# A change to a kernel

A Trainium2 kernel in raw Bass. Each change is traced through the code before it is run; then its result is given, and at the end why.

## The inputs

From the reference program:

~~~python
kernel_name = 'mk_xattn_seq_d2_seqx_r2_52de28'
~~~

The reference program's inputs, by name, type and shape:

~~~text
x: float32 [8, 512, 512]
ctx_1024: float32 [8, 512, 512]
fside_Bx1xSxS2_0: float32 [8, 1, 512, 512]
mask_Bx1x1xS2_ik0: int32 [8, 1, 1, 512]
mask_1x1xSxS_ik0: int32 [1, 1, 512, 512]
L0_xattn_w_q: float32 [512, 1024]
L0_xattn_w_k: float32 [512, 1024]
L0_xattn_w_v: float32 [512, 1024]
L0_xattn_w_o: float32 [1024, 512]
L0_xattn_ln_g: float32 [512]
L0_xattn_ln_b: float32 [512]
L1_xattn_sa_wq: float32 [512, 512]
L1_xattn_sa_bq: float32 [512]
L1_xattn_sa_wk: float32 [512, 512]
L1_xattn_sa_bk: float32 [512]
L1_xattn_sa_wv: float32 [512, 512]
L1_xattn_sa_bv: float32 [512]
L1_xattn_sa_wo: float32 [512, 512]
L1_xattn_sa_bo: float32 [512]
L1_xattn_ca_wq: float32 [512, 512]
L1_xattn_ca_bq: float32 [512]
L1_xattn_ca_wk: float32 [512, 512]
L1_xattn_ca_bk: float32 [512]
L1_xattn_ca_wv: float32 [512, 512]
L1_xattn_ca_bv: float32 [512]
L1_xattn_ca_wo: float32 [512, 512]
L1_xattn_ca_bo: float32 [512]
L1_xattn_ff_w1: float32 [2048, 512]
L1_xattn_ff_b1: float32 [2048]
L1_xattn_ff_w2: float32 [512, 2048]
L1_xattn_ff_b2: float32 [512]
L1_xattn_ln1_g: float32 [512]
L1_xattn_ln1_b: float32 [512]
L1_xattn_ln2_g: float32 [512]
L1_xattn_ln2_b: float32 [512]
L1_xattn_ln3_g: float32 [512]
L1_xattn_ln3_b: float32 [512]
~~~

## The kernel

This version passes the check below. Parts that the changes do not touch are left out, as marked.

~~~python
from contextlib import ExitStack, contextmanager
B, S, D, FF = 8, 512, 512, 2048
P = 128
NT = S // P
KT = D // P
NF = FF // P
AD = 512
NG = AD // P
COL = {"SA": 0, "CA": 12, "FF": 24, "ZERO": 40}
NCOL = 40
CONSTS = 4
ROW = {"L0": 0, "SA": 1, "CA": 2, "FF": 3}
class Stage:
    def __init__(self, name, dk, block, src, res, dst, context, bias, norm, eps, rows, cols):
        self.name, self.dk, self.block = name, dk, block
        self.src, self.res, self.dst = src, res, dst
        self.context, self.bias, self.norm, self.eps = context, bias, norm, eps
        self.rows, self.cols = rows, cols
        self.heads = AD // dk
        self.per_group = P // dk
        self.steps = self.heads * NT
        self.scale = float(dk) ** -0.5
STAGES = [
    Stage("L0a", 64, 0, "x", "x", "half", True, "side", False, 0.0, None, "ZERO"),
    Stage("L0b", 64, 4, "x", "half", "x1", True, "side", True, 1e-6, "L0", "ZERO"),
    Stage("SA", 32, 8, "x1", "x1", "x2", False, "mask", True, 1e-5, "SA", "SA"),
    Stage("CA", 32, 12, "x2", "x2", "x3", True, None, True, 1e-5, "CA", "CA"),
# ... lines 28 to 40 stand in the diff
    "SIDE",
    "MAX",
    "PV",
    "HEAD_LO",
    "X_HI",
    "GROUP_HI",
    "GROUP_LO",
# ... lines 48 to 51 left out
    "RES",
    "STATS",
    "VAR",
    "NORM",
# ... lines 56 to 61 stand in the diff
def timetable(st):
    T, NH = st.steps, st.heads
    wide = st.dk == 64
    ev = []
    def add(slot, step, what=0):
        ev.append((slot, step, what))
    def job(name, slots, later=0):
        for part, slot in enumerate(slots):
            add(slot, "JOB", (name, part))
        if name[0] != "OUT":
            add(slots[-1] + 1 + later, "J_HI", name)
            add(slots[-1] + 2 + later, "J_LO", name)
    for s in range(T):
# ... lines 75 to 92 stand in the diff
    span = T // NG
    for g in range(NG):
        at = span * (g - 1) + (0 if wide else 8)
        job(("Q", g), [at, at, at + 1, at + 1])
        k_at = at + (1 if wide else 2)
        job(("K", g), [k_at, k_at, k_at + 1, k_at + 1])
    if wide:
# ... lines 100 to 108 left out
    for tt in range(NT):
# ... lines 110 to 119 left out
        step = 1 if wide else 2
# ... lines 121 to 136 left out
    return sorted(ev, key=lambda e: (e[0], STEPS.index(e[1])))
def body_steps(st, prev, nxt):
    T = st.steps
    ev = []
    for slot, step, what in timetable(st):
# ... lines 142 to 149 left out
class Tally:
    def __init__(self, sem, unit=1, credit=0):
        self.sem, self.unit, self.credit = sem, unit, credit
        self.n, self.per, self.turn, self.marks = 0, 0, None, {}
    def next(self):
        self.n += 1
        return self.n - 1
    def mark(self, name):
        self.marks[name] = self.n - 1
    def marked(self, name):
        return self.marks.get(name)
    def done(self, n):
        v = self.unit * (n + 1) + self.credit
        return v if self.turn is None else self.turn * (self.per * self.unit) + v
class RingTally(Tally):
    def __init__(self, sems, unit=16, credit=0):
        Tally.__init__(self, None, unit, credit)
        self.sems = sems
    def slot(self, n):
        return n % len(self.sems)
    def sem_of(self, n):
        return self.sems[n % len(self.sems)]
    def done(self, n):
        R = len(self.sems)
        v = self.unit * (n // R + 1) + self.credit
        return v if self.turn is None else self.turn * (self.per // R * self.unit) + v
# ... lines 176 to 184 left out
        t.turn = None
        t.n += per * (count - 1)
        t.marks = {k: v + per * (count - 1) for k, v in t.marks.items()}
def build(nc, x, ctx_t, side, key_mask, pair_mask, w, rows, cols, out):
# ... lines 189 to 192 left out
    BIG = 3.0e38
# ... lines 194 to 197 left out
    with ExitStack() as stack:
        def sb(name, shape, dt=F32):
            return stack.enter_context(nc.sbuf_tensor(name, shape, dt))
        def sem(name):
            return stack.enter_context(nc.semaphore(name))
        W = sb("W", [P, 8, KT, D], F32R)
        R = sb("R", [P, 8, KT, D], F32R)
        cT = R[:, 0:2]
        VAL = R[:, 2:4].rearrange("p a k n -> p (a k n)").rearrange("p (k n) -> p k n", k=NT)
        PT = [R[:, 4 + 2 * i:6 + 2 * i] for i in range(2)]
        xT = sb("xT", [P, 2, KT, S], F32R)
        RAW = sb("RAW", [P, 8, D])
        xs, cs = RAW[:, 0:2], RAW[:, 2:4]
        FB = RAW[:, 4:8]
# ... lines 212 to 225 stand in the diff
        VE = sb("VE", [P, NT])
        RD = sb("RD", [P, NT])
        CONST = sb("CONST", [P, 3])
        EPS = {1e-6: 1, 1e-5: 2}
        HF = PR
        HH, HL = QK[:, :], QS.rearrange("p r c n -> p (r c) n")[:, 0:4]
        psS = stack.enter_context(nc.psum_tensor("psS", [P, 2, 512], F32))
        psT = stack.enter_context(nc.psum_tensor("psT", [P, 3, 512], F32))
        psJ = stack.enter_context(nc.psum_tensor("psJ", [P, 2, 512], F32))
        psV = stack.enter_context(nc.psum_tensor("psV", [P, 512], F32))
        xs_full = [sem(f"xs_full{i}") for i in range(2)]
        ws_full = [sem(f"ws_full{i}") for i in range(8)]
        cs_full = [sem(f"cs_full{i}") for i in range(2)]
# ... lines 239 to 246 left out
        x_hi = sem("x_hi")
        w_hi = sem("w_hi")
        w_lo = sem("w_lo")
        cs_hi = sem("cs_hi")
        cs_lo = sem("cs_lo")
        s_full = sem("s_full")
# ... lines 253 to 259 stand in the diff
        t_evac = sem("t_evac")
        pv_full = sem("pv_full")
        pv_half = sem("pv_half")
        pv_evac = sem("pv_evac")
        o_hi = sem("o_hi")
        o_lo = sem("o_lo")
        j_full = sem("j_full")
        j_hi = sem("j_hi")
        j_evac = sem("j_evac")
        mask_ready = sem("mask_ready")
        side_ready = sem("side_ready")
        res_ready = sem("res_ready")
        mv_ready = sem("mv_ready")
        var_eps = sem("var_eps")
        rstd = sem("rstd")
# ... lines 275 to 287 left out
        qs_zero = sem("qs_zero")
        def w_part(b, part):
            return (W if b < 4 else R)[:, 2 * (b % 4) + part]
        def f32(ap):
# ... lines 292 to 303 stand in the diff
            half, pair, n = name[1], name[2], st.heads // 2
            v = VAL[:, 2 * pair:2 * pair + 2].rearrange("p t (h c) -> p t h c", c=2 * st.dk)
            return v[:, :, half * n:(half + 1) * n, part * st.dk:(part + 1) * st.dk]
        def projected(st, n):
            return psJ[:, n % 2].rearrange("p (t h c) -> p t h c", t=2, c=st.dk)
# ... lines 309 to 311 left out
        def stage_loop(eng, tal, st, names, run, before_drain=lambda st: None):
            per = counts(st)
            names = names + (["cs", "cs_hi", "cs_lo"] if st.context else [])
            names = names + (["mask", "mask_ready", "side", "side_ready"] if st.bias == "side" else [])
            names = names + (["mv", "var", "rstd", "gain", "y_sum", "y_done"] if st.norm else [])
            names = names + (["res"] if st.cols != "ZERO" else [])
            run(prologue(st), 0)
            run(body_steps(st, False, True), 0)
            with turns(eng, B - 2, [(tal[k], per[k]) for k in dict.fromkeys(names) if k in tal]) as r:
                run(body_steps(st, True, True), r + 1)
            run(body_steps(st, True, False), B - 1)
            before_drain(st)
            run(drain(st), B - 1)
        block = stack.enter_context(nc.Block())
        @block.sync
        def _(sp):
            tal = dict(xs=RingTally(xs_full), x_hi=Tally(x_hi, credit=2), cs=RingTally(cs_full),
                       cs_lo=Tally(cs_lo, credit=2), ws=RingTally(ws_full), w_lo=Tally(w_lo, credit=8),
# ... lines 330 to 333 left out
            sp.dma_start(COLS[:, 0:NCOL], cols).then_inc(rows_full, 16)
            def load_x(src, b, tt):
                n = tal["x_hi"].next()
                sp.wait_ge(x_hi, tal["x_hi"].done(n - 2))
                i = tal["xs"].next()
                sp.dma_start(xs[:, tal["xs"].slot(i)], dram[src][b, tt * P:(tt + 1) * P, :]).then_inc(
                    tal["xs"].sem_of(i), 16)
            def load_w(src):
# ... lines 342 to 344 left out
                sp.dma_start(RAW[:, tal["ws"].slot(i)], src).then_inc(tal["ws"].sem_of(i), 16)
            def load_c(st, b, tt):
                n = tal["cs_lo"].next()
                sp.wait_ge(cs_lo, tal["cs_lo"].done(n - 2))
                i = tal["cs"].next()
                sp.dma_start(cs[:, tal["cs"].slot(i)], ctx_t[b, tt * P:(tt + 1) * P, :]).then_inc(
                    tal["cs"].sem_of(i), 16)
            def load_res(res, b, tt):
                i = tal["y"].next()
                sp.wait_ge(y_stored[tt], tal["y"].done(i - NT))
                sp.dma_start(Y[:, tt], dram[res][b, tt * P:(tt + 1) * P, :]).then_inc(y_full[tt], 16)
# ... lines 356 to 362 left out
            def ahead(st):
                sp.wait_ge(x_hi, tal["x_hi"].done(tal["x_hi"].n - 1))
                if st.context:
                    sp.wait_ge(cs_lo, tal["cs_lo"].done(tal["cs_lo"].n - 1))
                sp.wait_ge(s_evac, tal["s"].done(tal["s"].n - 1))
# ... lines 368 to 381 left out
            for st in STAGES:
                new_stage(tal, st)
                begin(st.rows, st.cols != "ZERO", tiles(st.block, 4))
                if st.bias == "mask":
                    for qt in range(NT):
                        i = tal["side"].next()
                        sp.dma_start(FB[:, qt].bitcast(I32), pair_mask[0, 0, qt * P:(qt + 1) * P, :]).then_inc(
                            tal["side"].sem_of(i), 16)
                def run(steps, batch):
                    for step, k, off in steps:
# ... lines 392 to 402 left out
                        elif step == "LOAD_MASK":
                            last = tal["side_ready"].marked(NT - 1)
                            if last is not None:
                                sp.wait_ge(side_ready, tal["side_ready"].done(last))
                            sp.dma_start(ROWS[:, 0].bitcast(I32), key_mask[b, 0, 0:1, :].to_broadcast([P, S])).then_inc(
                                mask_full, 16)
                        elif step == "LOAD_SIDE":
                            i = tal["side"].next()
                            last = tal["s"].marked(st.steps - NT + k)
                            if last is not None:
                                sp.wait_ge(s_evac, tal["s"].done(last))
                            sp.dma_start(FB[:, k], side[b, 0, k * P:(k + 1) * P, :]).then_inc(tal["side"].sem_of(i), 16)
# ... lines 415 to 435 left out
            with turns(sp, B - 2, [(tal[k], NT) for k in ("xs", "x_hi", "y", "y_done")]) as r:
# ... lines 437 to 441 left out
            ff_stores(B - 1)
            for tt in range(NT):
                sp.wait_ge(y_stored[tt], tal["y"].done(tal["y"].n - NT + tt))
# ... lines 445 to 451 stand in the diff
            pe.wait_ge(qs_zero, 1)
            def three(dst, a, b, first=True, last=True):
                nc.tensor.matmul(dst, a[0], b[0], start=first, stop=False)
                nc.tensor.matmul(dst, a[0], b[1], start=False, stop=False)
                return nc.tensor.matmul(dst, a[1], b[0], start=False, stop=last)
            def parts(t, kt, cols):
                return [t[:, p, kt, cols] for p in range(2)]
            def w_parts(b, kt, cols):
                return [w_part(b, p)[:, kt, cols] for p in range(2)]
            def x_turn(tt, psum=psT, ring="t", evac=t_evac, full=t_full):
                i = tal["xs"].next()
                n = tal[ring].next()
                pe.wait_ge(tal["xs"].sem_of(i), tal["xs"].done(i))
                pe.wait_ge(evac, tal[ring].done(n - 2))
                for kt in range(KT):
                    mm = nc.tensor.transpose(psum[:, n % 2, kt * P:(kt + 1) * P],
                                             xs[:, tal["xs"].slot(i), kt * P:(kt + 1) * P], ID[:, :])
                mm.then_inc(full, 1)
            def weights(count):
                for _ in range(count):
                    n = tal["w_lo"].next()
                pe.wait_ge(w_lo, tal["w_lo"].done(n))
            for st in STAGES:
                dk = st.dk
# ... lines 476 to 481 stand in the diff
                    h, qt = divmod(k, NT)
                    n = tal["s"].next()
                    if qt == 0:
                        i = tal["stack"].next()
                        pe.wait_ge(stacked, tal["stack"].done(i))
                    pe.wait_ge(s_evac, tal["s"].done(n - 2))
                    tile = slice(qt * P, (qt + 1) * P)
                    q, kk, k_lo = (QS[:, h % 2, c] for c in range(3))
                    if dk == 64:
                        nc.tensor.matmul(psS[:, n % 2], q[:, tile], kk, start=True, stop=False)
                        mm = nc.tensor.matmul(psS[:, n % 2], q[:, tile], k_lo, start=False, stop=True)
# ... lines 493 to 512 stand in the diff
                        pe.wait_ge(t_evac, tal["t"].done(tal["t"].marked(("turned", NT * h + NT - 1))))
                        pe.wait_ge(pv_evac, tal["pv"].done(n - 1))
                    if h % (st.heads // 2) == 0 and kt % 2 == 0:
                        made = tal["j"].marked(("V", h // (st.heads // 2), kt // 2))
                        pe.wait_ge(j_evac, tal["j"].done(made))
                    for p in range(2):
                        mm = nc.tensor.matmul(psV[0:2 * dk], VAL[:, kt, 2 * dk * h:2 * dk * (h + 1)],
                                              PT[h % 2][:, p, kt, :], start=(kt == 0 and p == 0),
                                              stop=(kt == NT - 1 and p == 1))
                    if kt == NT - 1:
                        mm.then_inc(pv_full, 1)
                def job(name, part):
                    if part == 0:
                        n = tal["j"].next()
                        tal["j"].mark(name)
                        if name == ("Q", 0):
                            pe.wait_ge(j_evac, tal["j"].done(tal["j"].marked(("x", NT - 1))))
                        if name == ("K", 0) and st.context:
                            pe.wait_ge(cs_lo, tal["cs_lo"].done(tal["cs_lo"].marked(NT - 1)))
                        if name == ("OUT", 0):
                            pe.wait_ge(o_lo, tal["o_lo"].done(tal["o_lo"].marked(NG - 1)))
                        pe.wait_ge(j_evac, tal["j"].done(n - 2))
                    n = tal["j"].n - 1
                    kind, last = name[0], part == KT - 1
                    if kind in "QK":
                        cols = slice(name[1] * P, (name[1] + 1) * P)
                        data, b = (xT, 0) if kind == "Q" else (src, 1)
                        mm = three(psJ[:, n % 2], w_parts(b, part, cols), parts(data, part, slice(0, S)), part == 0, last)
                    elif kind == "OUT":
                        tile = slice(name[1] * P, (name[1] + 1) * P)
                        mm = three(psJ[:, n % 2], parts(OT, part, tile), w_parts(3, part, slice(0, D)), part == 0, last)
                    else:
                        half, which = AD // 2, part // 2
                        tile = slice((2 * name[2] + which) * P, (2 * name[2] + which + 1) * P)
                        for kt in (0, 1) if part % 2 == 0 else (2, 3):
                            mm = three(psJ[:, n % 2, which * half:(which + 1) * half], parts(src, kt, tile),
                                       w_parts(2, kt, slice(name[1] * half, (name[1] + 1) * half)), kt == 0, kt == KT - 1)
                    if last:
                        mm.then_inc(j_full, 1)
                def run(steps, batch):
                    for step, k, _ in steps:
                        if step == "SCORE":
# ... lines 555 to 560 stand in the diff
                        elif step == "PV":
                            values(*k)
                        elif step == "JOB":
                            job(*k)
                        elif step == "C_LO":
                            tal["cs_lo"].next()
                            tal["cs_lo"].mark(k)
# ... lines 568 to 574 stand in the diff
            def up(f, x_last):
                n = tal["u"].next()
                if f == 0:
                    pe.wait_ge(t_evac, tal["t"].done(x_last))
                pe.wait_ge(h_full, tal["u"].done(n - 2))
                for kt in range(KT):
                    mm = three(psS[:, n % 2], w_parts(f // 4, kt, slice((f % 4) * P, (f % 4 + 1) * P)),
                               parts(xT, kt, slice(0, S)), kt == 0, kt == KT - 1)
                mm.then_inc(u_full, 1)
            def down(f):
# ... lines 585 to 590 left out
                for tt in range(NT):
                    h = [t[:, n % 4, tt * P:(tt + 1) * P] for t in (HH, HL)]
                    mm = three(acc[tt], h, w_parts(4 + f // 4, f % 4, slice(0, D)), f == 0, f == NF - 1)
                mm.then_inc(h_used, 1)
# ... lines 595 to 605 left out
            for tt in range(NT):
                x_turn(tt)
            with turns(pe, B - 1, [(tal["xs"], NT), (tal["t"], NT), (tal["u"], NF), (tal["h"], NF), (tal["acc"], NT)]):
                ff(tal["t"].n - 1, True)
# ... lines 610 to 616 stand in the diff
            act.sem_inc(h_full, 2)
            act.wait_ge(const_ready, CONSTS)
            act.wait_ge(rows_full, 16)
            def split_hi(dst, src, which, done):
                i = tal[which].next()
                act.wait_ge(tal[which].sem_of(i), tal[which].done(i))
                nc.scalar.activation(dst, src[:, tal[which].slot(i)], ACT.Copy).then_inc(done, 1)
            def x_hi_part(tt, psum=psT, ring="t", full=t_full):
                n = tal[ring].next()
                act.wait_ge(full, tal[ring].done(n))
                nc.scalar.activation(xT[:, 0, :, tt * P:(tt + 1) * P],
                                     psum[:, n % 2].rearrange("p (k t) -> p k t", k=KT), ACT.Copy).then_inc(x_hi, 1)
            for st in STAGES:
                dk = st.dk
                last = tal["j"].marked(("OUT", NT - 1))
                new_stage(tal, st)
                for b in range(4):
                    if b == 3 and last is not None:
                        act.wait_ge(j_full, tal["j"].done(last))
                    for kt in range(KT):
                        split_hi(w_part(b, 0)[:, kt], RAW, "ws", w_hi)
                def projection_hi(name):
# ... lines 639 to 642 left out
                    if kind == "Q" and used is not None:
                        act.wait_ge(stacked, tal["stack"].done(used))
                    act.wait_ge(j_full, tal["j"].done(n))
                    if kind in "QK":
                        col = bias_col(st, kind, g)
                        nc.scalar.activation(QK[:, 2 * "QK".index(kind)], psJ[:, n % 2], ACT.Identity,
                                             bias=COLS[:, col:col + 1]).then_inc(j_hi, 1)
                    else:
                        nc.scalar.activation(value_part(st, name, 0), projected(st, n), ACT.Copy).then_inc(j_hi, 1)
                def head_lo(h):
                    g, j = divmod(h, st.per_group)
                    n = tal["pv"].next()
                    act.wait_ge(pv_full, tal["pv"].done(n))
                    if j == 0:
# ... lines 657 to 682 stand in the diff
                            split_hi(cT[:, 0, k], cs, "cs", cs_hi)
                        elif step == "HEAD_LO":
                            head_lo(k)
                        elif step == "HEAD_SUM":
                            tal["pv_evac"].next()
                        elif step == "GROUP_HI":
                            group_hi(k)
                        elif step == "J_HI":
                            projection_hi(k)
                        elif step == "OUT_SUM":
                            tal["j"].next()
                            tal["j"].mark(("OUT", k))
# ... lines 695 to 701 stand in the diff
                if b == 3:
                    act.wait_ge(j_full, tal["j"].done(last))
                for kt in range(KT):
                    split_hi(w_part(b, 0)[:, kt], RAW, "ws", w_hi)
            def relu(f):
# ... lines 707 to 710 left out
                nc.scalar.activation(HF[:, n % 4], psS[:, n % 2], ACT.Relu,
                                     bias=COLS[:, COL["FF"] + f:COL["FF"] + f + 1]).then_inc(h_full, 1)
# ... lines 713 to 717 left out
                for tt in range(NT):
                    x_hi_part(tt)
            for f in range(NF):
                relu(f)
# ... lines 722 to 728 stand in the diff
                       y_sum=Tally(y_sum), mask_ready=Tally(mask_ready), mv=Tally(mv_ready), gain=Tally(y_gain))
            nc.vector.memset(CONST[:, 0:1], -0.5).then_inc(const_ready, 1)
            nc.vector.memset(CONST[:, 1:2], 1e-6).then_inc(const_ready, 1)
            nc.vector.memset(CONST[:, 2:3], 1e-5).then_inc(const_ready, 1)
            nc.vector.memset(COLS[:, NCOL:NCOL + NG], 0.0).then_inc(const_ready, 1)
            dve.sem_inc(s_evac, 2)
            dve.sem_inc(t_evac, 2)
            dve.sem_inc(pv_evac, 1)
            dve.sem_inc(j_evac, 2)
            dve.sem_inc(o_lo, 1)
            dve.sem_inc(acc_evac, NT)
            dve.sem_inc(w_lo, 8)
            dve.sem_inc(cs_lo, 2)
# ... lines 742 to 744 left out
            def x_lo_part(tt, psum=psT, ring="t", evac=t_evac):
                n = tal[ring].next()
                i = tal["x_hi"].next()
                dve.wait_ge(x_hi, tal["x_hi"].done(i))
                hi, lo = (xT[:, p, :, tt * P:(tt + 1) * P] for p in range(2))
                nc.vector.tensor_tensor(lo, psum[:, n % 2].rearrange("p (k t) -> p k t", k=KT), f32(hi),
                                        ALU.subtract).then_inc(evac, 1)
            def split_lo(dst, hi, src, ring, which, split, done):
                n = tal[which].next()
                dve.wait_ge(split, tal[which].done(n))
                nc.vector.tensor_tensor(dst, src[:, n % ring], f32(hi), ALU.subtract).then_inc(done, 1)
# ... lines 756 to 762 left out
            def normalise(tt):
# ... lines 764 to 767 left out
                nc.vector.scalar_tensor_tensor(out=Y[:, tt], in0=Y[:, tt], scalar=MV[:, tt, 0:1], in1=ROWS[:, 1],
                                               op0=ALU.subtract, op1=ALU.mult).then_inc(y_gain, 1)
                dve.wait_ge(rstd, tal["rstd"].done(n))
                dve.wait_ge(y_gain, tal["gain"].done(i))
                nc.vector.scalar_tensor_tensor(out=Y[:, tt], in0=Y[:, tt], scalar=RD[:, tt:tt + 1], in1=ROWS[:, 2],
                                               op0=ALU.mult, op1=ALU.add).then_inc(y_done, 1)
            rows_seen = 16
            for st in STAGES:
                dk = st.dk
# ... lines 777 to 783 left out
                if st.bias == "mask":
                    for qt in range(NT):
                        i = tal["side"].next()
                        dve.wait_ge(side_full[qt], tal["side"].done(i))
                        nc.vector.tensor_scalar(FB[:, qt], FB[:, qt].bitcast(I32), 0.0, -FILL, ALU.is_equal,
                                                ALU.mult).then_inc(conv_done, 1)
                    dve.wait_ge(conv_done, NT)
                    gate()
                def largest(k):
                    n = tal["s"].next()
                    if st.bias == "side" and k < NT:
                        i = tal["side_ready"].marked(k)
                        dve.wait_ge(side_ready, tal["side_ready"].done(i))
                    dve.wait_ge(s_full, tal["s"].done(n))
# ... lines 798 to 807 stand in the diff
                    tal["j_own"].next()
                    i = tal["j_hi"].next()
                    kind, g = name[0], name[1]
                    dve.wait_ge(j_hi, tal["j_hi"].done(i))
                    if kind in "QK":
                        col, qk = bias_col(st, kind, g), 2 * "QK".index(kind)
                        nc.vector.scalar_tensor_tensor(
                            out=QK[:, qk + 1], in0=psJ[:, n % 2], scalar=COLS[:, col:col + 1], in1=f32(QK[:, qk]),
                            op0=ALU.add, op1=ALU.subtract).then_inc(j_evac, 1)
                    else:
                        nc.vector.tensor_tensor(value_part(st, name, 1), projected(st, n), f32(value_part(st, name, 0)),
                                                ALU.subtract).then_inc(j_evac, 1)
# ... lines 820 to 828 stand in the diff
                    dve.wait_ge(o_hi, tal["o_hi"].done(i))
                    nc.vector.scalar_tensor_tensor(
                        out=OT[:, 1, g], in0=OG[:, :], scalar=COLS[:, col:col + 1], in1=f32(OT[:, 0, g]),
                        op0=ALU.add, op1=ALU.subtract).then_inc(o_lo, 1)
                def out_sum(tt):
                    n = tal["j"].next()
                    tal["j_own"].next()
                    tal["j_own"].mark(tt)
                    i = tal["y"].next()
                    dve.wait_ge(j_full, tal["j"].done(n))
                    if st.cols != "ZERO":
                        m = tal["res"].next()
                        dve.wait_ge(res_ready, tal["res"].done(m))
                    else:
                        dve.wait_ge(y_full[tt], tal["y"].done(i))
                    nc.vector.tensor_tensor(Y[:, tt], psJ[:, n % 2], Y[:, tt], ALU.add).then_inc(j_evac, 1)
                def run(steps, batch):
                    for step, k, _ in steps:
                        if step == "P_LO":
                            h, qt = divmod(k, NT)
                            n = tal["t"].next()
# ... lines 850 to 864 stand in the diff
                            tal["side_ready"].mark(k)
                            dve.wait_ge(side_full[k], tal["side"].done(i))
                            if k == 0:
                                dve.wait_ge(mask_ready, tal["mask_ready"].done(tal["mask_ready"].n - 1))
                            nc.vector.scalar_tensor_tensor(out=FB[:, k], in0=FB[:, k], scalar=1.0 / st.scale, in1=ROWS[:, 0],
                                                           op0=ALU.mult, op1=ALU.add).then_inc(side_ready, 1)
                        elif step == "MAX":
                            largest(k)
                        elif step == "HEAD_SUM":
# ... lines 874 to 884 left out
                        elif step == "NORM":
                            if st.norm:
                                normalise(k)
                            else:
                                dve.wait_ge(j_evac, tal["j_own"].done(tal["j_own"].marked(k)))
                                dve.sem_inc(y_norm, 1)
                        elif step == "ROWMASK":
                            i = tal["mask"].next()
                            tal["mask_ready"].next()
# ... lines 894 to 900 stand in the diff
            for b in range(8):
                for kt in range(KT):
                    split_lo(w_part(b, 1)[:, kt], w_part(b, 0)[:, kt], RAW, 8, "w_hi", w_hi, w_lo)
            rows_seen += 48
            dve.wait_ge(rows_full, rows_seen)
            def hidden(f):
# ... lines 907 to 912 left out
                dve.wait_ge(h_hi, tal["hi"].done(m))
                nc.vector.tensor_tensor(HL[:, n % 4], HF[:, n % 4], f32(HH[:, n % 4]), ALU.subtract).then_inc(h_lo, 1)
            def sums():
                dve.wait_ge(h_used, tal["used"].done(tal["used"].n - 1))
                for tt in range(NT):
# ... lines 918 to 920 left out
                    dve.wait_ge(res_ready, tal["res"].done(m))
# ... lines 922 to 938 left out
            per = dict(x_hi=NT, t=NT, h=NF, used=NF, hi=NF, res=NT, acc_own=NT, rstd=NT, y_sum=NT, mv=NT, gain=NT)
# ... lines 940 to 943 left out
                statistics(tt)
            for tt in range(NT):
                normalise(tt)
# ... lines 947 to 957 stand in the diff
            def issued(which):
                last_op[0] = which
                tal[which].next()
            nc.gpsimd.memset(ID[:, :], 0.0).then_inc(ident_zero, 1)
            pool.wait_ge(ident_zero, 1)
            nc.gpsimd.affine_select(out=ID[:, :], in_=ID[:, :], compare_op=ALU.not_equal, fill=1.0, base=0,
# ... lines 964 to 970 left out
            def residual(tt):
# ... lines 972 to 975 left out
                nc.gpsimd.tensor_tensor(Y[:, tt], Y[:, tt], ROWS[:, 0], ALU.add).then_inc(res_ready, 1)
            def deviation(tt, eps):
# ... lines 978 to 985 left out
                nc.gpsimd.tensor_tensor(RD[:, tt:tt + 1], VE[:, tt:tt + 1], CONST[:, 0:1], ALU.pow).then_inc(rstd, 1)
            rows_seen = 16
            for st in STAGES:
                new_stage(tal, st)
                if st.name == "SA":
                    pool.wait_ge(s_full, tal["s"].done(tal["s"].n - 1))
# ... lines 992 to 997 left out
                def stack_piece(h, piece):
                    if piece == 0:
                        if h % st.per_group == 0:
                            split = tal["j"].marked(("K", h // st.per_group))
                            pool.wait_ge(j_evac, tal["j"].done(split))
                        used = tal["s"].marked((h - 2) % st.heads * NT + NT - 1)
                        if used is not None:
                            pool.wait_ge(s_full, tal["s"].done(used))
# ... lines 1006 to 1008 left out
                    dk, j = st.dk, h % st.per_group
                    src = f32(QK[j * dk:(j + 1) * dk])
                    dst = QS[:, h % 2]
                    pair = [src[:, 0:3:2], src[:, 1:3], src[:, 3] if dk == 64 else src[:, 0:4:3]][piece]
                    to = dst[0:dk, 2] if dk == 64 and piece == 2 else dst[piece * dk:(piece + 1) * dk, 0:2]
                    nc.gpsimd.tensor_scalar(to, pair, 1.0, 1.0, ALU.mult, ALU.mult).then_inc(stacked, 1)
                def run(steps, batch):
                    for step, k, _ in steps:
                        if step == "SCORE":
                            tal["s"].next()
                            tal["s"].mark(k)
                        elif step in ("J_LO", "X_LO", "OUT_SUM"):
                            tal["j"].next()
# ... lines 1022 to 1040 stand in the diff
            pool.wait_ge(rows_full, rows_seen)
            for tt in range(NT):
                residual(tt)
            with turns(pool, B - 1, [(tal[k], NT) for k in ("y", "mv", "var", "res", "rstd")]):
# ... lines 1045 to 1093 left out
~~~

## The check

Each version is built for the chip and then run in the instruction-level simulator with its race detector on. The run must end, and the outputs must be finite and agree with the reference within bounds. A version can fail by a data race, a semaphore race, a deadlock, NaN or inf, wrong values, a read of memory that it has not written, or a refusal by the build. The simulator fills memory that was never written with NaN and refuses most reads of bytes that still belong to an earlier tile.

## Change 1, to the kernel above

~~~diff
--- before.py
+++ after.py
@@ -28,13 +28,16 @@
 ]
 FF_BLOCK, FF_EPS = 16, 1e-5
 STEPS = [
-    "PROB",
     "P_LO",
+    "RECIP",
+    "SPREAD",
     "X_LO",
     "HEAD_SUM",
     "J_LO",
     "OUT_SUM",
+    "SCALE",
     "P_HI",
+    "PASS",
     "EXP",
     "SCORE",
     "X_TURN",
@@ -56,6 +59,7 @@
     "ROWMASK",
     "JOB",
     "TURN",
+    "R_TURN",
     "LOAD_X", "LOAD_C", "LOAD_MASK", "LOAD_SIDE", "LOAD_RES",
     "STORE",
 ]
@@ -75,18 +79,23 @@
         add(s, "SCORE", s)
         add(s, "MAX", s)
         add(s + 1, "EXP", s)
-        add(s + 2, "PROB", s)
-        add(s + 3, "TURN", s)
-        add(s + 4, "P_HI", s)
-        add(s + 5, "P_LO", s)
+        add(s + 2, "TURN", s)
+        add(s + 3, "P_HI", s)
+        add(s + 4, "P_LO", s)
     for h in range(NH):
         for kt in range(NT):
-            add(NT * h + (9, 9, 10, 10)[kt], "PV", (h, kt))
-        add(NT * h + 11, "HEAD_LO", h)
-        add(NT * h + 12, "HEAD_SUM", h)
+            add(NT * h + (8, 8, 9, 9)[kt], "PV", (h, kt))
+        add(NT * h + 10, "HEAD_LO", h)
+        add(NT * h + 11, "HEAD_SUM", h)
         if h % st.per_group == st.per_group - 1:
-            add(NT * h + 13, "GROUP_HI", h // st.per_group)
-            add(NT * h + 14, "GROUP_LO", h // st.per_group)
+            g = h // st.per_group
+            add(NT * h + 5, "RECIP", g)
+            add(NT * h + 6, "SPREAD", g)
+            add(NT * h + 10, "R_TURN", g)
+            add(NT * h + 11, "PASS", g)
+            add(NT * h + 12, "SCALE", g)
+            add(NT * h + 13, "GROUP_HI", g)
+            add(NT * h + 14, "GROUP_LO", g)
         for piece in range(3):
             first = (-4, -3, -2) if wide else (-3, -2, -2)
             add(NT * h + (first[piece] if h % st.per_group == 0 else piece - 5), "STACK", (h, piece))
@@ -212,14 +221,15 @@
         QK = sb("QK", [P, 4, S], F32R)
         QS = sb("QS", [P, 2, 3, S], F32R)
         PR = sb("PR", [P, 4, S])
+        RB = PR[:, 3]
         OT = sb("OT", [P, 2, NG, S], F32R)
         OG = sb("OG", [P, S])
         Y = sb("Y", [P, NT, D])
         ROWS = sb("ROWS", [P, 3, D])
         COLS = sb("COLS", [P, NCOL + NG])
         MN = sb("MN", [P, 8])
-        SM = sb("SM", [P, 8])
-        RS = sb("RS", [P, 8])
+        SM = sb("SM", [P, 2, 4 * NT])
+        RS = sb("RS", [P, 2, 4 * NT])
         ID = sb("ID", [P, P])
         ST = sb("ST", [P, NT, 6])
         MV = sb("MV", [P, NT, 2])
@@ -253,7 +263,7 @@
         s_evac = sem("s_evac")
         exp_done = sem("exp_done")
         recip_done = sem("recip_done")
-        p_ready = sem("p_ready")
+        r_spread = sem("r_spread")
         stacked = sem("stacked")
         t_full = sem("t_full")
         t_hi = sem("t_hi")
@@ -292,12 +302,25 @@
             return ap.bitcast(F32)
         def counts(st):
             T, H = st.steps, st.heads
-            return dict(xs=NT, x_hi=NT, cs=KT, cs_hi=KT, cs_lo=KT, s=T, s_full=T, exp=T, recip=T, p=T, t=T, t_hi=T,
-                        pv=H, pv_half=H, pv_evac=H, o_hi=NG, o_lo=NG, j=2 * NG + 3 * NT, j_own=2 * NG + 3 * NT,
+            return dict(xs=NT, x_hi=NT, cs=KT, cs_hi=KT, cs_lo=KT, s=T, s_full=T, exp=T, recip=NG, spread=NG, t=T + NG, t_hi=T,
+                        pv=H, pv_half=H, pv_own=H, pv_evac=H, t_own=T + NG, o_hi=NG, o_lo=NG, j=2 * NG + 3 * NT, j_own=2 * NG + 3 * NT,
                         j_hi=2 * NG + NT, stack=H, pieces=3 * H, mask=1, mask_ready=1, side=NT, side_ready=NT, res=NT, y=NT, mv=NT,
                         var=NT, rstd=NT, y_norm=NT, gain=NT, y_done=NT, y_sum=NT)
-        def turned(st, k):
-            return psT[:, 1 if k == st.steps - 1 else k % 3]
+        def turned(place):
+            return psT[:, place]
+        def places(st):
+            order = sorted([(k + 2, 0, k) for k in range(st.steps)] +
+                           [(NT * (g + 1) * st.per_group - NT + 10, 1, ("R", g)) for g in range(NG)])
+            return {what: i % 3 for i, (_, _, what) in enumerate(order)}
+        def beside(st):
+            return (7, 15) if st.dk == 64 else (7,)
+        def prob(st, k):
+            if k in beside(st):
+                return PR[:, 3]
+            return PR[:, (k - sum(1 for b in beside(st) if b < k)) % 3]
+        def row_sums(st, t, g):
+            n = st.per_group * NT
+            return t[:, g % 2, 0:n].rearrange("p (t j) -> p t j", j=st.per_group)
         def bias_col(st, which, g):
             return COL[st.cols] + (0 if st.cols == "ZERO" else "QKV".index(which) * NG) + g
         def value_part(st, name, part):
@@ -445,7 +468,7 @@
         @block.tensor
         def _(pe):
             tal = dict(xs=RingTally(xs_full), w_lo=Tally(w_lo, credit=8), cs_lo=Tally(cs_lo, credit=2), s=Tally(s_evac, credit=2),
-                       p=Tally(p_ready), t=Tally(t_evac, credit=2), pv=Tally(pv_evac, credit=1),
+                       exp=Tally(exp_done), spread=Tally(r_spread), t=Tally(t_evac, credit=2), pv=Tally(pv_evac, credit=1),
                        o_lo=Tally(o_lo, credit=1), j=Tally(j_evac, credit=2), stack=Tally(stacked, unit=3))
             pe.sem_inc(h_used, 4)
             pe.wait_ge(ident_ready, 1)
@@ -476,6 +499,8 @@
                 src = cT if st.context else xT
                 new_stage(tal, st)
                 weights(4 * KT)
+                if tal["t"].n:
+                    pe.wait_ge(t_evac, tal["t"].done(tal["t"].n - 1))
                 if st.dk == 32:
                     pe.wait_ge(qs_zero, 2)
                 def score(k):
@@ -493,20 +518,29 @@
                     else:
                         mm = nc.tensor.matmul(psS[:, n % 2], q[:, tile], kk, start=True, stop=True)
                     mm.then_inc(s_full, 1)
-                def turn(k):
-                    n = tal["t"].next()
-                    i = tal["p"].next()
-                    pe.wait_ge(p_ready, tal["p"].done(i))
-                    slot = 1 if k == st.steps - 1 else k % 3
-                    last = tal["t"].marked(("slot", slot))
+                place = places(st)
+                def turn_place(what):
+                    tal["t"].next()
+                    last = tal["t"].marked(("place", place[what]))
                     if last is not None:
                         pe.wait_ge(t_evac, tal["t"].done(last))
-                    tal["t"].mark(("slot", slot))
+                    tal["t"].mark(("place", place[what]))
+                    return turned(place[what])
+                def turn(k):
+                    i = tal["exp"].next()
+                    pe.wait_ge(exp_done, tal["exp"].done(i))
+                    dst = turn_place(k)
                     for kt in range(NT):
-                        mm = nc.tensor.transpose(turned(st, k)[:, kt * P:(kt + 1) * P], PR[:, k % 4, kt * P:(kt + 1) * P],
-                                                 ID[:, :])
+                        mm = nc.tensor.transpose(dst[:, kt * P:(kt + 1) * P], prob(st, k)[:, kt * P:(kt + 1) * P], ID[:, :])
                     mm.then_inc(t_full, 1)
                     tal["t"].mark(("turned", k))
+                def turn_reciprocals(g):
+                    i = tal["spread"].next()
+                    pe.wait_ge(r_spread, tal["spread"].done(i))
+                    dst = turn_place(("R", g))
+                    for tt in range(NT):
+                        mm = nc.tensor.transpose(dst[:, tt * P:(tt + 1) * P], RB[:, tt * P:(tt + 1) * P], ID[:, :])
+                    mm.then_inc(t_full, 1)
                 def values(h, kt):
                     if kt == 0:
                         n = tal["pv"].next()
@@ -555,6 +589,8 @@
                             score(k)
                         elif step == "TURN":
                             turn(k)
+                        elif step == "R_TURN":
+                            turn_reciprocals(k)
                         elif step == "X_TURN":
                             x_turn(k, psJ, "j", j_evac, j_full)
                             tal["j"].mark(("x", k))
@@ -568,7 +604,7 @@
                         elif step == "GROUP_LO":
                             tal["o_lo"].next()
                             tal["o_lo"].mark(k)
-                stage_loop(pe, tal, st, ["xs", "s", "p", "t", "pv", "o_lo", "j", "stack"], run)
+                stage_loop(pe, tal, st, ["xs", "s", "exp", "spread", "t", "pv", "o_lo", "j", "stack"], run)
             tal.update(u=Tally(h_full, credit=2), h=Tally(h_lo, credit=4), acc=Tally(acc_evac, credit=NT))
             weights(8 * KT)
             acc = [psJ[:, 0], psJ[:, 1], psV[:, :], psT[:, 2]]
@@ -610,7 +646,7 @@
             ff(tal["t"].n - 1, False)
         @block.scalar
         def _(act):
-            tal = dict(ws=RingTally(ws_full), cs=RingTally(cs_full), t=Tally(t_full), s=Tally(s_evac, credit=2), pv=Tally(pv_full),
+            tal = dict(ws=RingTally(ws_full), cs=RingTally(cs_full), t=Tally(t_full), t_own=Tally(t_evac, credit=2), s=Tally(s_evac, credit=2), pv=Tally(pv_full),
                        o_lo=Tally(o_lo, credit=1), pv_evac=Tally(pv_evac, credit=1), j=Tally(j_full),
                        stack=Tally(stacked, unit=3))
             act.sem_inc(x_hi, 2)
@@ -657,26 +693,35 @@
                         i = tal["o_lo"].next()
                         act.wait_ge(o_lo, tal["o_lo"].done(i - 1))
                     nc.scalar.activation(OG[j * dk:(j + 1) * dk, :], psV[dk:2 * dk], ACT.Copy).then_inc(pv_half, 1)
+                place = places(st)
                 def group_hi(g):
                     last = tal["j"].marked(("OUT", NT - 1))
                     if g == 0 and last is not None:
                         act.wait_ge(j_full, tal["j"].done(last))
                     col = bias_col(st, "V", g)
-                    act.wait_ge(pv_evac, tal["pv_evac"].done(tal["pv_evac"].n - 1))
+                    act.wait_ge(t_evac, tal["t_own"].done(tal["t_own"].marked(("R", g))))
                     nc.scalar.activation(OT[:, 0, g], OG[:, :], ACT.Identity, bias=COLS[:, col:col + 1]).then_inc(o_hi, 1)
                 def run(steps, batch):
                     for step, k, _ in steps:
                         if step == "EXP":
                             n = tal["s"].next()
                             act.wait_ge(s_evac, tal["s"].done(n))
-                            nc.scalar.activation(PR[:, k % 4], PR[:, k % 4], ACT.Exp, bias=MN[:, k % 8:k % 8 + 1], scale=-1.0,
-                                                 accum_out=SM[:, k % 8:k % 8 + 1]).then_inc(exp_done, 1)
+                            h, qt = divmod(k, NT)
+                            g, j = divmod(h, st.per_group)
+                            nc.scalar.activation(prob(st, k), prob(st, k), ACT.Exp, bias=MN[:, k % 8:k % 8 + 1], scale=-1.0,
+                                                 accum_out=row_sums(st, SM, g)[:, qt, j:j + 1]).then_inc(exp_done, 1)
                         elif step == "P_HI":
                             h, qt = divmod(k, NT)
                             n = tal["t"].next()
+                            tal["t_own"].next()
                             act.wait_ge(t_full, tal["t"].done(n))
                             nc.scalar.activation(PT[h % 2][:, 0, :, qt * P:(qt + 1) * P],
-                                                 turned(st, k).rearrange("p (k t) -> p k t", k=NT), ACT.Copy).then_inc(t_hi, 1)
+                                                 turned(place[k]).rearrange("p (k t) -> p k t", k=NT),
+                                                 ACT.Copy).then_inc(t_hi, 1)
+                        elif step == "PASS":
+                            tal["t"].next()
+                            tal["t_own"].next()
+                            tal["t_own"].mark(("R", k))
                         elif step == "X_HI":
                             x_hi_part(k, psJ, "j", j_full)
                         elif step == "C_HI":
@@ -695,7 +740,7 @@
                         elif step == "STACK" and k[1] == 2:
                             tal["stack"].next()
                             tal["stack"].mark(k[0])
-                stage_loop(act, tal, st, ["t", "s", "pv", "o_lo", "pv_evac", "j", "stack"], run)
+                stage_loop(act, tal, st, ["t", "t_own", "s", "pv", "o_lo", "pv_evac", "j", "stack"], run)
             tal.update(u=Tally(u_full), h=Tally(h_lo, credit=4))
             last = tal["j"].marked(("OUT", NT - 1))
             for b in range(8):
@@ -722,7 +767,7 @@
         @block.vector
         def _(dve):
             tal = dict(x_hi=Tally(x_hi, credit=2), w_hi=Tally(w_hi), cs_hi=Tally(cs_hi), s=Tally(s_full), exp=Tally(exp_done),
-                       t_hi=Tally(t_hi), t=Tally(t_full), pv_half=Tally(pv_half), pv=Tally(pv_full), o_hi=Tally(o_hi),
+                       t_hi=Tally(t_hi), t=Tally(t_full), pv_half=Tally(pv_half), pv_own=Tally(pv_evac, credit=1), o_hi=Tally(o_hi),
                        j=Tally(j_full), j_hi=Tally(j_hi), j_own=Tally(j_evac, credit=2),
                        acc_own=Tally(acc_evac, credit=NT), mask=Tally(mask_full, unit=16), side=RingTally(side_full),
                        side_ready=Tally(side_ready), y=RingTally(y_full), res=Tally(res_ready), rstd=Tally(rstd),
@@ -798,10 +843,10 @@
                     if st.bias:
                         gate()
                         nc.vector.tensor_tensor_reduce(
-                            out=PR[:, k % 4], in0=psS[:, n % 2], in1=FB[:, k % NT], scale=-st.scale, scalar=BIG,
+                            out=prob(st, k), in0=psS[:, n % 2], in1=FB[:, k % NT], scale=-st.scale, scalar=BIG,
                             op0=ALU.add, op1=ALU.min, accum_out=MN[:, k % 8:k % 8 + 1]).then_inc(s_evac, 1)
                     else:
-                        nc.vector.tensor_scalar(PR[:, k % 4], psS[:, n % 2], -st.scale, None, ALU.mult, ALU.min,
+                        nc.vector.tensor_scalar(prob(st, k), psS[:, n % 2], -st.scale, None, ALU.mult, ALU.min,
                                                 accum_out=MN[:, k % 8:k % 8 + 1]).then_inc(s_evac, 1)
                 def projection_lo(name):
                     n = tal["j"].next()
@@ -820,9 +865,20 @@
                 def head_sum(h):
                     j = h % st.per_group
                     n = tal["pv_half"].next()
+                    tal["pv_own"].next()
                     og = OG[j * dk:(j + 1) * dk, :]
                     dve.wait_ge(pv_half, tal["pv_half"].done(n))
                     nc.vector.tensor_tensor(og, psV[0:dk], og, ALU.add).then_inc(pv_evac, 1)
+                place = places(st)
+                def row_reciprocals(g):
+                    i = tal["exp"].marked(NT * ((g + 1) * st.per_group - 1) + NT - 1)
+                    dve.wait_ge(exp_done, tal["exp"].done(i))
+                    nc.vector.reciprocal(row_sums(st, RS, g), row_sums(st, SM, g)).then_inc(recip_done, 1)
+                def scale_group(g):
+                    n = tal["t"].next()
+                    dve.wait_ge(t_full, tal["t"].done(n))
+                    dve.wait_ge(pv_evac, tal["pv_own"].done(tal["pv_own"].n - 1))
+                    nc.vector.tensor_tensor(OG[:, :], turned(place["R", g]), OG[:, :], ALU.mult).then_inc(t_evac, 1)
                 def group_lo(g):
                     i = tal["o_hi"].next()
                     col = bias_col(st, "V", g)
@@ -850,15 +906,18 @@
                             i = tal["t_hi"].next()
                             dve.wait_ge(t_hi, tal["t_hi"].done(i))
                             hi, lo = (PT[h % 2][:, p, :, qt * P:(qt + 1) * P] for p in range(2))
-                            nc.vector.tensor_tensor(lo, turned(st, k).rearrange("p (k t) -> p k t", k=NT), f32(hi),
+                            nc.vector.tensor_tensor(lo, turned(place[k]).rearrange("p (k t) -> p k t", k=NT), f32(hi),
                                                     ALU.subtract).then_inc(t_evac, 1)
                         elif step == "X_LO":
                             tal["j_own"].next()
                             x_lo_part(k, psJ, "j", j_evac)
-                        elif step == "PROB":
-                            n = tal["exp"].next()
-                            dve.wait_ge(exp_done, tal["exp"].done(n))
-                            nc.vector.reciprocal(RS[:, k % 8:k % 8 + 1], SM[:, k % 8:k % 8 + 1]).then_inc(recip_done, 1)
+                        elif step == "EXP":
+                            tal["exp"].next()
+                            tal["exp"].mark(k)
+                        elif step == "RECIP":
+                            row_reciprocals(k)
+                        elif step == "SCALE":
+                            scale_group(k)
                         elif step == "SIDE":
                             i = tal["side"].next()
                             tal["side_ready"].next()
@@ -894,7 +953,7 @@
                             dve.wait_ge(mask_full, tal["mask"].done(i))
                             nc.vector.tensor_scalar(ROWS[:, 0], ROWS[:, 0].bitcast(I32), 0.0, -FILL, ALU.is_equal,
                                                     ALU.mult).then_inc(mask_ready, 1)
-                stage_loop(dve, tal, st, ["x_hi", "s", "exp", "t_hi", "t", "pv_half", "o_hi", "j", "j_hi", "j_own", "y"],
+                stage_loop(dve, tal, st, ["x_hi", "s", "exp", "t_hi", "t", "pv_half", "pv_own", "o_hi", "j", "j_hi", "j_own", "y"],
                            run)
             tal.update(h=Tally(h_full, credit=2), used=Tally(h_used, credit=4), hi=Tally(h_hi))
             acc = [psJ[:, 0], psJ[:, 1], psV[:, :], psT[:, 2]]
@@ -947,11 +1006,11 @@
         @block.gpsimd
         def _(pool):
             tal = dict(recip=Tally(recip_done), y=RingTally(y_full), mv=Tally(mv_ready), var=Tally(var_eps),
-                       j=Tally(j_evac, credit=2), s=Tally(s_full), p=Tally(p_ready), pieces=Tally(stacked),
+                       j=Tally(j_evac, credit=2), s=Tally(s_full), spread=Tally(r_spread), t=Tally(t_full), pieces=Tally(stacked),
                        res=Tally(res_ready), rstd=Tally(rstd))
             last_op = [None]
             def settle(shifts):
-                sems = dict(p=p_ready, pieces=stacked, res=res_ready, rstd=rstd)
+                sems = dict(spread=r_spread, pieces=stacked, res=res_ready, rstd=rstd)
                 if last_op[0] and (shifts or last_op[0] == "pieces"):
                     own = tal[last_op[0]]
                     pool.wait_ge(sems[last_op[0]], own.done(own.n - 1))
@@ -1022,19 +1081,26 @@
                             tal["j"].mark(k)
                         elif step == "STACK":
                             stack_piece(*k)
-                        elif step == "PROB":
+                        elif step in ("TURN", "R_TURN"):
+                            tal["t"].next()
+                            if step == "TURN" and k in beside(st):
+                                tal["t"].mark("beside")
+                        elif step == "SPREAD":
                             n = tal["recip"].next()
                             settle(False)
                             pool.wait_ge(recip_done, tal["recip"].done(n))
+                            if tal["t"].marked("beside") is not None:
+                                pool.wait_ge(t_full, tal["t"].done(tal["t"].marked("beside")))
                             gate()
-                            issued("p")
-                            nc.gpsimd.tensor_scalar(PR[:, k % 4], PR[:, k % 4], RS[:, k % 8:k % 8 + 1], 1.0, ALU.mult,
-                                                    ALU.mult).then_inc(p_ready, 1)
+                            issued("spread")
+                            wide = row_sums(st, RS, k).unsqueeze(3).to_broadcast([P, NT, st.per_group, st.dk])
+                            nc.gpsimd.tensor_scalar(RB[:, :].rearrange("p (t j d) -> p t j d", t=NT, j=st.per_group), wide,
+                                                    1.0, 1.0, ALU.mult, ALU.mult).then_inc(r_spread, 1)
                         elif step == "RES" and st.cols != "ZERO":
                             residual(k)
                         elif step == "VAR" and st.norm:
                             deviation(k, st.eps)
-                stage_loop(pool, tal, st, ["recip", "j", "s", "p", "pieces"] + (["y"] if st.cols != "ZERO" else []), run)
+                stage_loop(pool, tal, st, ["recip", "j", "s", "spread", "t", "pieces"] + (["y"] if st.cols != "ZERO" else []), run)
                 if st.cols == "ZERO":
                     tal["y"].n += B * NT
             rows_seen += 48
~~~

### Trace

1. Hunks in order.
- STEPS and timetable: PROB goes; TURN, P_HI, P_LO and the PV/HEAD steps move one slot earlier; RECIP, SPREAD, R_TURN, PASS, SCALE are added per group.
- Buffers: RB aliases PR[:,3]; SM and RS become [P,2,16].
- Semaphore p_ready becomes r_spread.
- Helpers: counts has t=T+NG; `places` deals psT banks modulo 3; `prob` deals PR slots; `row_sums` gives views.
- PE: a wait on t_evac at stage start, `turn_place`, `turn`, `turn_reciprocals`.
- ACT: group_hi waits on t_evac, EXP accumulates into SM, PASS only counts.
- DVE: row_reciprocals and scale_group; MAX writes prob.
- Pool: SPREAD writes RB; t_full is counted.

2. PR slots, dk=64. T=32 and 7, 15 are set aside, leaving 30 for three slots, so the cycle closes over a batch. Probability k is written by MAX at slot k and read by TURN at slot k+2. The next user, k+3 or k+4, is written by MAX after `dve.wait_ge(s_full, ...)`. SCORE k+3 sits on PE after TURN k, and the Trainium skill says matmuls complete in program order, so s_full covers the read. For dk=32, T=64 with 7 aside leaves 63, again a multiple of 3. No race there.

3. RB against `prob` 7 and 15, dk=64. SPREAD g is at 8g+10 and R_TURN g at 8g+14. MAX 7 is at 7, TURN 7 at 9, SPREAD 0 at 10: Pool waits on t_full for "beside". R_TURN 0 is at 14, before SCORE 15, so MAX 15 is ordered. TURN 15 is at 17, SPREAD 1 at 18: the same wait. SPREAD 2 (26) overwrites what R_TURN 1 (22) read: its recip_done follows exp_done 23, which follows SCORE 23, which is behind R_TURN 1 on PE. R_TURN 3 lands at 38, slot 6 of the next batch, before SCORE 7. The windows are disjoint.

4. SM and RS. EXP writes SM[:, g%2]; RECIP g waits for the group's last EXP (k=7 for g=0, dk=64). Group g+2's EXP waits on s_evac from a MAX that DVE issues after RECIP g. RS is rewritten by RECIP g+2 long after r_spread g reached PE and a later SCORE reached DVE. Shapes: [P,NT,per_group,dk] fills 4*128=512 columns, matching RB. Transposing block tt puts head j, lane d on partition j*dk+d with queries along the free axis, which is OG's layout. SCALE reads one PSUM operand and one SBUF operand, which is legal.

5. Order of the t counts. PE issues TURN k at k+2 and R_TURN at NT*h+10. DVE has P_LO k at k+4 and SCALE at NT*h+12, with P_LO earlier in STEPS. ACT has P_HI at k+3 and PASS at NT*h+11. All orders agree, so each t_full and t_evac value names the same turn everywhere.

6. Banks of psT, dk=64. Are the waits satisfiable? T+NG=36, divisible by 3. R0 has slot 14 after TURN 0..12, so index 13, bank 1; the last user is TURN 10, whose P_LO is at slot 14, and DVE reaches it after MAX 13, whose SCORE is already issued. TURN 15 (index 16, bank 1, slot 17) waits for SCALE 0 at slot 16. Across the batch: R3 is index 35, bank 2, at folded slot 6; the last user is TURN 2, P_LO slot 6. TURN 5 (bank 2, PE slot 7) then waits for SCALE at DVE slot 8. Ahead of that DVE needs MAX 7, and SCORE stands before TURN in STEPS at slot 7, so SCORE 7 is issued. HEAD_SUM 7 of the old batch is at folded slot 7, from PV at folded slots 4 and 5. This stage advances.

7. Banks of psT, dk=32 (SA, CA). heads=16, per_group=4, T=64, so T+NG=68, and 68 mod 3 is 2. `places` restarts at 0 each batch. R g has slot 16(g+1)-4+10 = 16g+22. R3 is at 70, after 64 TURNs and three earlier R turns: index 67, bank 1. TURN 63 is index 66, bank 0; TURN 0 is also bank 0.

8. First question: TURN 0 (slot 2) waits for P_LO 63 (slot 67, folded 3). DVE must first pass MAX 2, whose SCORE 2 is earlier in PE slot 2. ACT's P_HI 63 is at folded slot 2 and needs TURN 63 at folded slot 1. That wait can be met.

9. Second question: R3 of the old batch folds to slot 70-64=6. The body of `body_steps` is left out, but three calls (no previous, both, no next) and per-batch counts show the overlap, and slots past T belong in the next body. TURN 4 of the new batch is also at slot 6, index 4, bank 1, equal to R3's bank. By STEPS, TURN precedes R_TURN. `turn_place(4)` marks ("place", 1); then `turn_place(("R", 3))` finds that mark and executes `pe.wait_ge(t_evac, tal["t"].done(last))`, which requires P_LO 4.

10. P_LO 4 is at DVE slot 8. DVE's in-order stream must first pass slot 7, which holds MAX 7: `dve.wait_ge(s_full, tal["s"].done(n))`. SCORE 7 is in PE slot 7, behind the blocked R_TURN in slot 6. PE waits for DVE's P_LO 4; DVE waits for PE's SCORE 7. Neither can move.

11. Could the hidden merge place the old batch's R_TURN before TURN 4 in slot 6? Then R3 waits only for TURN 1, P_LO slot 5, and passes. But TURN 4 would then wait on bank 1 for R3's SCALE, at 72-64 = slot 8, again behind MAX 7 and SCORE 7. The cycle remains in either order.

12. Can the counts release the wait early? t_evac gets credit 2 and one increment each for P_LO and SCALE. `done(n)` is n+1+credit, and the value for TURN 4 needs P_LO 4's own increment. No other increment supplies it.

13. Remaining places. OG: SCALE waits on pv_evac, group_hi on t_evac for ("R", g), group_lo on o_hi; head_lo of the next group waits on o_lo. Those are ordered. The stage-start t_evac wait on PE is met because the preceding drain holds its P_LO and SCALE on DVE. In batch 0 of SA no folded R3 exists, so the fault begins in batch 1.

14. Weighing: L0a and L0b look sound. In SA, the second batch stops on every schedule, because two in-order queues wait on each other through bank 1. No earlier race or bad value was found. The forecast is a deadlock.

Verdict before the run: it deadlocks (chance of passing: 4 in 100).

### Result

The version deadlocked.

~~~text
DeadlockException: Deadlock detected!
simulate(): machine quiescent with 14 timeline(s) still parked — deadlock:
  Core 0: DVE waits for PE, PE waits for DVE.
  The program has branches, so an instruction said to be still to come may never run.
  Core 0: DVE is stuck at I-21054 (EventSemaphore, just before kernel.py:845): s_full (Sem134) is 583 and must be >= 584. PE I-6746 (Matmult, kernel.py:519) adds 1 on each pass of its loop, and PE is stuck in that loop at I-6920; 319 more instructions would add to it.
  Core 0: PE is stuck at I-6920 (Matmult, kernel.py:542): t_evac (Sem142) is 649 and must be >= 650. DVE I-20977 (TensorTensor, kernel.py:909) adds 1 on each pass of its loop, and DVE is stuck in that loop at I-21054; 356 more instructions would add to it.
  Core 0: SP is stuck at I-633 (DMACopy, kernel.py:383): y_done (Sem159) is 32 and must be >= 33. DVE I-21217 (TensorScalarPtr, kernel.py:817) would add 1, but comes 98 instructions after I-21054, where DVE is stuck; 
~~~

## Trying a fix

Steps 9 and 10 found it. DVE's s_full 584 is 512 plus SCORE 7 of SA's second batch (64 + 8); PE's t_evac 650 is 576 + 2 + 72, P_LO 4's increment, awaited by the folded R_TURN 3. `places` must deal banks in folded issue order.

~~~diff
--- before.py
+++ after.py
@@ -310,6 +310,6 @@
             return psT[:, place]
         def places(st):
-            order = sorted([(k + 2, 0, k) for k in range(st.steps)] +
-                           [(NT * (g + 1) * st.per_group - NT + 10, 1, ("R", g)) for g in range(NG)])
+            order = sorted([((k + 2) % st.steps, 0, k) for k in range(st.steps)] +
+                           [((NT * (g + 1) * st.per_group - NT + 10) % st.steps, 1, ("R", g)) for g in range(NG)])
             return {what: i % 3 for i, (_, _, what) in enumerate(order)}
         def beside(st):
~~~

With dk=32, TURN 4 takes bank 0 and R3 bank 1, last used by TURN 1, whose P_LO is at slot 5. The wrap of 68 leaves reuse two slots apart, where P_LO leads its slot; with dk=64 the 36 turns close evenly. R3 stays in bank 1, so the even count 1664 still suits the feed-forward `x_turn`. Left-out lines may hide a later fault. Chance of passing: 86 in 100.

The patched version passed the check.

The pass confirms that the patch cures the deadlock; it was not run on a chip. The forecast's "last used by TURN 1, whose P_LO is at slot 5" is false: in the new order R3 has index 7 and TURN 2 index 4, so bank 1 was last TURN 2's, with P_LO at slot 6. "R3 stays in bank 1" holds for `dk=32` alone; with `dk=64` it moves there from bank 2. Nothing of the change is given up, though at the `dk=32` wrap two banks are reused after two slots instead of three. `places` is the one dealer in the attention stages, so no other line there needs it.

## Why change 1 failed

The rule that decides is that two in-order queues must not each wait for work behind the other's wait; it comes from the code and the message. Before the change only probabilities used the ring in the attention stages, and `turned` dealt them by `k % 3` with bank 1 for the batch's last, so reuse stayed at least two slots apart. The Trainium skill's PSUM page gives VectorE a strict FIFO and in-order matmuls, so a chip would hang too (not run).

The trace in hindsight. The verdict before the run was right, and steps 9 and 10 decided it. Both waits fall in batch 1 of SA, as step 14 said.

Steps 9 and 11 rested on the left-out body of `body_steps`. The failing run settles the merge order: PE is stuck at kernel.py:542, which by the diff's line numbers is the transpose in `turn_reciprocals`, whereas a blocked TURN 4 would stand at the transpose in `turn`. The awaited count alone would not tell, since it would be the same in either order.

Step 6's claim that the `dk=64` stages advance is borne out by that run reaching SA. Step 13's claim about the stage-start wait rested on the left-out drain; the failing run passed that wait at the starts of L0b and SA, and the patched version passed it at CA's as well.

To carry over. When a ring of banks is dealt by slot in a software-pipelined loop, judge each reuse in the folded order in which the queue executes: the release that it waits for must not stand behind work that the reuse itself holds back. Dealing in that folded order is one way to get this. Check each batch's late entries against the next batch's early ones for every stage shape; the unfolded deal worked at `dk=64` and failed at `dk=32`.
